# A change to a kernel

A Trainium2 kernel in raw Bass. Each change is traced through the code before it is run; then its result is given, and at the end why.

## The inputs

From the reference program:

~~~python
kernel_name = 'mk_gnn_preln_d2_gnn_r16_6123b6'
~~~

The reference program's inputs, by name, type and shape:

~~~text
x: float32 [3125, 256]
src: int32 [100000]
dst: int32 [100000]
edge_weight: float32 [100000]
L0_gnn_W1: float32 [256, 256]
L0_gnn_b1: float32 [256]
L0_gnn_g1: float32 [256]
L0_gnn_be1: float32 [256]
L0_gnn_W2: float32 [256, 256]
L0_gnn_b2: float32 [256]
L0_gnn_g2: float32 [256]
L0_gnn_be2: float32 [256]
L0_gnn_Wp: float32 [256, 256]
L0_gnn_bp: float32 [256]
L1_gnn_W1: float32 [256, 512]
L1_gnn_attn_l1: float32 [8, 64]
L1_gnn_attn_r1: float32 [8, 64]
L1_gnn_W2: float32 [512, 256]
L1_gnn_attn_l2: float32 [1, 256]
L1_gnn_attn_r2: float32 [1, 256]
~~~

## The kernel

This version passes the check below. Parts that the changes do not touch are left out, as marked.

~~~python
from contextlib import ExitStack
import concourse.bass as bass
from concourse import mybir
F32 = mybir.dt.float32
I32 = mybir.dt.int32
BF16 = mybir.dt.bfloat16
F8 = mybir.dt.float8e4
ALU = mybir.AluOpType
ACT = mybir.ActivationFunctionType
AX = mybir.AxisListType.X
P = 128
N = 3125
NB = 25
NP = NB * P
# ... lines 15 to 25 left out
GW = 20 * P
D = 256
BIG = 1.0e30
EPS = 1e-5
# ... lines 30 to 36 stand in the diff
SB = 16
NSL = 13
SL0 = 8
SW = NSL * P
RB = 3
NPAIR = 392
NHEX = 49
HX = NB * 64
# ... lines 45 to 57 left out
    def inc(self, name=None):
        self.n += 1
        if name is not None:
            self.at[name] = self.n
        return self.sem, 1
    def last(self):
        return self.sem, self.n
# ... lines 65 to 127 left out
for name_ in (["bcast chunks", "bcast chunks 2", "bcast windows", "regs"] + [("slot table", n_) for n_ in range(12)] + ["pas", "counts"]
# ... lines 129 to 131 left out
def program(nc, x, src, dst, ew, w1, b1, g1, be1, w2, b2, g2, be2, wp, bp,
            gw1, al1, ar1, gw2, al2, ar2, out):
    ctx = ExitStack()
    with ctx:
        def sb(name, shape, dt=F32):
            return ctx.enter_context(nc.sbuf_tensor(name, shape, dt))
        def sem(name):
# ... lines 139 to 145 stand in the diff
        tab_d = dram("tab_d", [N1, 3 * P], I32)
        edp_d = dram("edp_d", [EP + 2], I32)
        trlo_d = dram("trlo_d", [16 * NG, P], BF16)
        trhi_d = dram("trhi_d", [16 * NG, P], BF16)
# ... lines 150 to 160 stand in the diff
        mid = sb("mid", [P, 2 * J + 2048])
        negh, negt = mid[:, 0:J], mid[:, J:2 * J]
        ndl = mid[:, 2 * J:2 * J + 1024].rearrange("p (u n) -> p u n", u=2)
        srci = mid[:, 2 * J + 1024:].bitcast(I32).rearrange("p (u n) -> p u n", u=2)
# ... lines 165 to 177 left out
        ones = sb("ones", [P, P])
# ... lines 179 to 183 left out
        pidx = sb("pidx", [P, 1])
        kidx = sb("kidx", [P, 1])
        small = sb("small", [P, 512])
# ... lines 187 to 194 stand in the diff
        rstd = sb("rstd", [P, NB])
        nmr = sb("nmr", [P, NB])
        nmu = sb("nmu", [P, NB])
# ... lines 198 to 200 left out
        den = sb("den", [P, NB, 8])
# ... lines 202 to 212 left out
        ps = ctx.enter_context(nc.psum_tensor("ps", [P, 8 * 512], F32))
        def bank(i):
            return ps[:, 512 * i:512 * (i + 1)]
        pbig = [ps[:, 1024 * i:1024 * (i + 1)] for i in range(3)]
        tp = [bank(4), bank(5)]
        mp = [bank(6), bank(7)]
# ... lines 219 to 221 left out
        def col(ap, w):
            return bc(ap.rearrange("p (k o) -> p k o", o=1), [P, ap.shape[1], w])
        def every(ap, n):
            return bc(ap.rearrange("p (o d) -> p o d", o=1), [P, n, ap.shape[1]])
        a1f = a1[:, :, :].rearrange("p b n -> p (b n)")
        exps_ps = bank(7)[:, 0:128].rearrange("p (q w) -> p q w", q=8)
# ... lines 228 to 233 stand in the diff
        zrow = a3[0:1, 4000:4512]
        last = a3[0:1, 5500:5500 + 3 * P].bitcast(I32)
        junk = a3[:, 4600:4600 + N1]
        srows = a0[:, 0:3 * SW].bitcast(I32).rearrange("p (k w) -> p k w", k=NSL)
        srowf = a0[:, 0:3 * SW].rearrange("p (k w) -> p k w", k=NSL)
        s_int = a0[:, 3 * SW:4 * SW].bitcast(I32)
        s_far = a0[:, 3 * SW:4 * SW]
        s_lo = a0[:, 4 * SW:5 * SW]
        s_hi = a0[:, 5 * SW:6 * SW].bitcast(I32)
        s_code = a0[:, 6 * SW:7 * SW]
        t_lo, t_code = (a4[:, S // 2 * i:S // 2 * (i + 1)].bitcast(BF16) for i in range(2))
# ... lines 245 to 248 left out
        iox = oh[:, :, :, :].rearrange("p a b c -> p (a b c)")[:, 0:P * SG // 2].bitcast(BF16).rearrange("p (d s) -> p d s", s=SG)
        ohr = a0[:, 0:RB * SB * P // 2].bitcast(BF16).rearrange("p (r g d s) -> p r g d s", r=RB, g=SB // SG, s=SG)
        mvr = a0[:, RB * SB * P // 2:RB * SB * (P + 4 * WC) // 2].bitcast(BF16).rearrange("p (r g k d s) -> p r g k d s", r=RB, k=4, g=SB // SG, s=SG)
        stage = a3[:, 0:4 * HX].rearrange("p (u k n) -> p u k n", u=2, k=2)
        piece = [a0[:, PC * u:PC * (u + 1)] for u in range(NPC)]
        asmall = a0[:, PC * NPC:PC * NPC + HX]
        a6 = a0[:, PC * NPC + HX:13000]
# ... lines 256 to 271 left out
        trb = [a4[:, o:o + 448].bitcast(BF16).rearrange("p (g e) -> p g e", e=P) for o in (0, 448)]
        rows2f = a6[:, 0:3072]
        rows2 = rows2f.bitcast(I32).rearrange("p (k u w) -> p k u w", k=4, u=2)
        rf2 = a4[:, 896:1920].rearrange("p (k w) -> p k w", k=4)
        ytw, ytf = a6[:, 0:256], a6[:, 256:512]
# ... lines 277 to 288 stand in the diff
        msmall = a4[:, 0:HX]
        coef = [wts[:, 512 * i:512 * (i + 1)] for i in range(R2)]
        rows_d = [a1f[:, 3200 * i:3200 * (i + 1)] for i in range(2)]
        el2 = a1f[:, 0:J].rearrange("p (j h) -> p j h", h=1)
# ... lines 293 to 304 left out
        elv = a0[:, 0:JH * 8]
        ers = [a0[:, 6400:6400 + JH * 8], a1f[:, JH * 8:2 * JH * 8]]
        fvs = a1f[:, 0:JH * 8]
        ctm = a4[0:8, 0:4 * (P + 1)].rearrange("p (k n) -> p k n", k=4)
        def ysl(slot, K=2):
            return yt[:, :, :].rearrange("p u n -> p (u n)")[:, P * K * slot:P * K * (slot + 1)]
# ... lines 311 to 322 left out
        mx_out, msmall_in, src2_in = (sem(n) for n in ("mx_out", "msmall_in", "src2_in"))
# ... lines 324 to 340 left out
        act_gelu, act_norm, act_keep, act_exp = (sem(n) for n in ("act_gelu", "act_norm", "act_keep", "act_exp"))
        pe_look, pe_carry = sem("pe_look"), sem("pe_carry")
        head_oh, head_mm, head_add, head_mul, head_ex = (sem(n) for n in ("head_oh", "head_mm", "head_add", "head_mul", "head_ex"))
# ... lines 344 to 346 left out
        V = Steps(sem("vector_step"))
# ... lines 348 to 362 left out
        def vector(e):
            regs = [e.alloc_register(f"vb{i}") for i in range(4)]
            def plan(sh, n, top, o, ci, name):
# ... lines 366 to 379 left out
                e.tensor_scalar(nbs, bs, -128.0, None, ALU.mult).then_inc(*V.inc())
                e.tensor_tensor(cs, sio[:, 0:n], bs, ALU.subtract).then_inc(*V.inc())
# ... lines 382 to 385 left out
            def fold(g, at, k, i, n, c, H):
                e.wait_ge(*V.last())
                e.tensor_tensor(ftmp[:, 0:n], g[:, k, 0:n], at[:, i, :], ALU.mult).then_inc(*V.inc())
# ... lines 389 to 414 left out
            for k in range(0, NSL, 2):
                e.tensor_scalar(junk, pbig[0][:, 0:N1], sio[:, k:k + 1], None, ALU.is_le, ALU.add, accum_out=cs[:, k:k + 1]).then_inc(*V.inc())
                e.wait_ge(*V.last())
                e.tensor_copy(smalli[:, k:k + 1], cs[:, k:k + 1]).then_inc(*V.inc(("slot chunks", k)))
                e.wait_ge(*V.last())
            e.wait_ge(pe_prep, PREP["bcast windows"])
            for k in range(4):
                e.wait_ge(*V.last())
                e.tensor_scalar(junk, pbig[1][:, 0:N1], wio[:, k:k + 1], None, ALU.is_lt, ALU.add, accum_out=cw[:, k:k + 1]).then_inc(*V.inc())
            e.wait_ge(*V.last())
            e.wait_ge(act_chunks, 2 * (NSL // 2))
            e.tensor_tensor(vs, sio[:, :], cs, ALU.subtract).then_inc(*V.inc())
            e.tensor_tensor(cw, cw, wio[:, :], ALU.add).then_inc(*V.inc())
            e.wait_ge(*V.last())
            e.tensor_scalar(m4v, vs, -float(WIN), None, ALU.mult).then_inc(*V.inc())
# ... lines 430 to 440 left out
            e.scalar_tensor_tensor(out=vs, in0=vs, scalar=float(W2), in1=bkf, op0=ALU.mult, op1=ALU.add).then_inc(*V.inc("slot numbers"))
# ... lines 442 to 495 left out
            def job(name):
# ... lines 497 to 519 left out
                elif kind == "histogram":
# ... lines 521 to 527 left out
                    e.tensor_tensor(ohh[:, u, 0:jn, :], every(iotab[:, 0:NB], jn), col(hib[:, j0:j0 + jn], NB), ALU.is_equal).then_inc(*V.inc(("histogram", g)))
# ... lines 529 to 534 left out
                elif kind == "kidx":
                    e.tensor_scalar(small[:, 480:483], ioc[:, 1:4], 25.0, None, ALU.mult).then_inc(*V.inc())
# ... lines 537 to 541 left out
                    e.scalar_tensor_tensor(out=kidx[:, :], in0=small[:, 488:489], scalar=-25.0, in1=pidx[:, :],
                                           op0=ALU.mult, op1=ALU.add).then_inc(*V.inc("kidx"))
# ... lines 544 to 554 left out
                elif kind == "neg":
# ... lines 556 to 559 left out
                    elif name[1] == 1:
                        e.wait_ge(*V.last())
                        e.tensor_scalar(negh[:, :], negh[:, :], BIG, -BIG, ALU.mult, ALU.add).then_inc(*V.inc())
                        e.tensor_scalar(negt[:, :], negt[:, :], BIG, -BIG, ALU.mult, ALU.add).then_inc(*V.inc())
# ... lines 564 to 575 left out
                elif kind == "count":
                    if name[1] == 0:
                        e.wait_ge(*V.last())
                        e.memset(cnt, 0.0).then_inc(*V.inc())
                        e.tensor_scalar(small[:, 32:32 + NB], ioc[:, 0:NB], float(P), -0.5, ALU.mult, ALU.add).then_inc(*V.inc("thresholds"))
# ... lines 581 to 583 left out
                elif kind == "counts":
                    e.wait_ge(counts_act, NB - SPLIT)
                    e.wait_ge(*V.last())
                    e.tensor_scalar(small[:, SPLIT:NB], small[:, 64 + SPLIT:64 + NB], float(J), 0.5, ALU.add, ALU.mult).then_inc(*V.inc("counts"))
# ... lines 588 to 591 left out
                elif kind == "turned":
                    w, part = name[1:]
                    o = (slo, shi)[w]
                    if part == 0:
# ... lines 596 to 603 left out
                        e.tensor_copy(o, sti).then_inc(*V.inc(("parts", w)))
# ... lines 605 to 622 left out
                elif kind == "ndl":
                    e.wait_ge(pe_prep, PREP[name])
                    e.tensor_scalar(ndl[:, name[1], :], mp[1][:, :], -1.0, None, ALU.mult).then_inc(*V.inc(name))
# ... lines 626 to 629 left out
            def conv(number, name, o):
# ... lines 631 to 633 left out
                if name == "stats":
# ... lines 635 to 637 left out
                    e.tensor_tensor(h, bank(5)[:, 0:D], vec[:, ib, :], ALU.add).then_inc(*V.inc(("product free", number, o)))
                    e.wait_ge(*V.last())
                    stats(b, h, ("mv", number, o))
                elif name == "gelu":
                    e.wait_ge(scaled, SCALED[number, "stats", o])
                    e.scalar_tensor_tensor(out=h, in0=h, scalar=nmu[:, b:b + 1], in1=vec[:, ib + 1, :], op0=ALU.add, op1=ALU.mult).then_inc(*V.inc())
                    e.wait_ge(*V.last())
                    e.scalar_tensor_tensor(out=h, in0=h, scalar=rstd[:, b:b + 1], in1=vec[:, ib + 2, :],
                                           op0=ALU.mult, op1=ALU.add).then_inc(*V.inc(("h", number, o)))
                elif name == "residual":
                    e.wait_ge(pe_project, o + 1)
                    e.tensor_tensor(xres[:, b, :], xres[:, b, :], bank(6)[:, 0:D], ALU.add).then_inc(*V.inc(("x", o)))
                    e.wait_ge(*V.last())
                    stats(b, xres[:, b, :], ("mv", 3, o))
                elif name == "keep":
                    e.wait_ge(pe_features, o + 1)
                    eb = bank(0)[:, 0:16] if o >= TAILED else bank(6)[:, D:D + 16]
# ... lines 655 to 664 left out
            for t in range(max(CONV1) + 1):
# ... lines 666 to 668 left out
                if t == 4:
                    e.wait_ge(small_in, 16)
                    d = asmall[:, SMALL * (NB - 1):SMALL * NB]
                    e.tensor_tensor(d, d, ident[:, 0:SMALL], ALU.add).then_inc(*V.inc("own rows of the last"))
# ... lines 673 to 676 left out
            e.wait_ge(hist_mm, NG)
            e.tensor_copy(deg[:, :], mp[0][:, 0:NB]).then_inc(*V.inc("deg"))
            e.wait_ge(tr_out, 64)
# ... lines 680 to 686 stand in the diff
                e.wait_ge(*V.last())
                e.tensor_tensor_scan(small[:, 32:32 + NB], ones[:, 0:NB], small[:, 0:NB], 0.0, ALU.mult, ALU.add).then_inc(*V.inc())
                e.wait_ge(*V.last())
                e.tensor_tensor(small[:, 64:64 + NB], small[:, 32:32 + NB], small[:, 0:NB], ALU.subtract).then_inc(*V.inc())
                e.wait_ge(*V.last())
                e.tensor_tensor(small[:, 64:64 + NB], small[:, 64:64 + NB], mp[0][:, 32:32 + NB], ALU.add).then_inc(*V.inc("deg read"))
                e.tensor_scalar(small[:, 96:96 + NB], deg[:, :], 0.0, 1.0e6, ALU.is_equal, ALU.mult).then_inc(*V.inc())
# ... lines 694 to 697 left out
            def one_hots(g):
# ... lines 699 to 702 left out
                e.tensor_scalar(obo[:, u, 0:16 * P], obb[:, u, 0:16 * P], pidx[:, :], None, ALU.is_equal, saturate=False).then_inc(*V.inc())
                e.tensor_scalar(obo[:, u, 16 * P:GW], obb[:, u, 16 * P:GW], kidx[:, :], None, ALU.not_equal, saturate=False).then_inc(*V.inc(("one hots", g)))
            def own_blocks():
                nb = small[:, 0:400].bitcast(BF16).rearrange("p (t h b) -> p t h b", t=4, h=8)
                e.tensor_scalar(nb, bc(ident[:, 0:100].rearrange("p (t o b) -> p t o b", t=4, o=1), [P, 4, 8, NB]),
                                -BIG, None, ALU.mult).then_inc(*V.inc())
# ... lines 709 to 723 left out
            def tables(H, el_sb, r):
# ... lines 725 to 729 left out
                e.tensor_tensor(r, el, tv[0], ALU.subtract).then_inc(*V.inc())
# ... lines 731 to 733 left out
                e.tensor_tensor(r, r, tv[1], ALU.subtract).then_inc(*V.inc())
                e.wait_ge(*V.last())
                e.tensor_copy(tv[2], r).then_inc(*V.inc(("look", H)))
            def found(H, i, to):
# ... lines 738 to 740 left out
                pp = pbig[i % 3 if H == 1 else RING["look", i][0]][:, 0:per * stride].rearrange("p (t w) -> p t w", w=stride)
# ... lines 742 to 744 left out
            def border():
                t = a0[:, 9800:10000].rearrange("p (h b) -> p h b", h=8)
# ... lines 747 to 749 left out
                e.tensor_reduce(bcol[:, :], t, AX, ALU.max).then_inc(*V.inc("border col"))
            def er_sweeps(pause):
# ... lines 752 to 760 left out
                V.at["er col"] = V.n
                MARK["er col"] = SLOT[0]
# ... lines 763 to 769 left out
                e.scalar_tensor_tensor(out=bmax[:, :], in0=bmax[:, :], scalar=0.2, in1=bmax[:, :], op0=ALU.mult, op1=ALU.max).then_inc(*V.inc())
# ... lines 771 to 782 left out
            def leaky(u, c0, c1):
# ... lines 784 to 790 left out
                e.scalar_tensor_tensor(out=o[:, xx:y], in0=o[:, xx:y], scalar=0.2, in1=o[:, xx:y],
                                       op0=ALU.mult, op1=ALU.max).then_inc(*V.inc(("leaky", u)))
# ... lines 793 to 797 left out
            def largest(u, pause, s=0):
# ... lines 799 to 825 left out
                for i, (xx, y) in enumerate(((0, hf), (hf, JH * 8))):
                    e.tensor_tensor(fvs[:, xx:y], o[:, xx:y], fvs[:, xx:y], ALU.subtract).then_inc(*V.inc(("less max", u, i)))
                    yield
                MARK["less max", u] = SLOT[0]
            def first_half():
# ... lines 831 to 866 left out
                e.memset(acc1[:, 0:3136], 0.0).then_inc(*V.inc("acc clear"))
# ... lines 868 to 892 left out
            def source_block(g):
                m = min(16, J - 16 * g)
                e.tensor_tensor(ohh2[SRC_AT[g]][:, 0:m, :], every(iotab[:, 0:NB], m), col(hib2[:, 16 * g:16 * g + m], NB), ALU.is_equal).then_inc(*V.inc())
            def attention2():
                e.memset(mxn, 0.0).then_inc(*V.inc("mxn clear"))
                e.tensor_scalar(els[:, 0, :], elr[:, :, 0], 0.8, None, ALU.mult).then_inc(*V.inc())
                e.tensor_scalar(els[:, 1, :], elr[:, :, 0], 0.2, None, ALU.mult).then_inc(*V.inc("el parts"))
                e.memset(feat2[:, :, D:D + 1], 1.0).then_inc(*V.inc("ones"))
                tables(1, elr[:, :, 0:1], a1f[:, 2000:2000 + NB].rearrange("p (h b) -> p h b", h=1))
                source_block(0)
                for g in range(NG):
# ... lines 904 to 908 left out
                    e.tensor_tensor(picked[:, g % 2, 0:m, :], pbig[g % 3][:, 0:512].rearrange("p (t w) -> p t w", w=32)[:, 0:m, 0:NB], ohh2[SRC_AT[g]][:, 0:m, :],
                                    ALU.mult).then_inc(*V.inc(("found", 1, g)))
# ... lines 911 to 925 left out
                def node_rows(k):
# ... lines 927 to 931 left out
                    e.scalar_tensor_tensor(out=mxn[:, c], in0=mxn[:, c], scalar=0.2, in1=mxn[:, c], op0=ALU.mult, op1=ALU.max).then_inc(*V.inc())
                    e.wait_ge(*V.last())
                    e.tensor_tensor(rn[:, 0, c], er, mxn[:, c], ALU.subtract).then_inc(*V.inc())
                    e.scalar_tensor_tensor(out=rn[:, 1, c], in0=er, scalar=0.2, in1=mxn[:, c], op0=ALU.mult, op1=ALU.subtract).then_inc(*V.inc(("node rows", k)))
                def node_row(k):
                    w = min(512, NP - 512 * k)
                    e.wait_ge(rows2_mm, 2 * NTH2[k])
                    e.tensor_copy(rows_d[1][:, 512 * k:512 * k + w], bank(4 * (k % 2) + 1)[:, 0:w]).then_inc(*V.inc(("row of nodes", k)))
                def argument(t):
# ... lines 941 to 944 left out
                    if hi == 0:
                        e.wait_ge(act_rows, NTH2[i % 7])
                        e.wait_ge(*V("row of nodes", i % 7))
                    e.scalar_tensor_tensor(out=coef[t % R2][:, 0:w], in0=rows_d[0][:, c0:c0 + w], scalar=els[:, 0, hi:hi + 1],
                                           in1=rows_d[1][:, c0:c0 + w], op0=ALU.add, op1=ALU.max).then_inc(*V.inc(("argument", t)))
                def coefficient(t):
                    i, hi = TILES2[t]
                    e.wait_ge(act_coef, t + 1)
                    if i < 0:
                        if hi == 0:
                            e.wait_ge(msmall_in, 16)
                        o, m = coef[t % R2][:, 0:SMALL], msmall[:, SMALL * hi:SMALL * (hi + 1)]
# ... lines 957 to 962 left out
                    e.scalar_tensor_tensor(out=o, in0=o, scalar=2.0, in1=m, op0=ALU.min, op1=ALU.mult).then_inc(*V.inc(("coefficient", t)))
                def output(i):
# ... lines 965 to 972 left out
                    for j in range(n):
                        b = b0 + j
                        e.scalar_tensor_tensor(out=xres[0:p, b, :], in0=acc[:, j, 0:D], scalar=deg[0:p, b:b + 1], in1=xres[0:p, b, :],
                                               op0=ALU.mult, op1=ALU.add).then_inc(*V.inc(("out", i)))
# ... lines 977 to 999 left out
            def add_heads(s):
                e.wait_ge(head_mm, s + 1)
                if s:
                    e.wait_ge(head_add, s)
# ... lines 1004 to 1011 stand in the diff
                if s % 4 == 0:
# ... lines 1013 to 1022 stand in the diff
                        found_b(i)
                SLOT[0] = s
                for _ in range(2 if s < max(AFTER) else 4):
                    next(steps, None)
# ... lines 1027 to 1039 stand in the diff
                    e.tensor_scalar(src2, src2, 7, None, ALU.arith_shift_right).then_inc(*V.inc())
                    e.wait_ge(*V.last())
                    e.tensor_copy(hib2, src2).then_inc(*V.inc())
                    e.wait_ge(*V.last())
                if name == "elu":
                    e.tensor_tensor(blk, blk, col(den[:, b, :], 64), ALU.mult).then_inc(*V.inc())
# ... lines 1046 to 1048 left out
                    e.tensor_scalar(o, blk, 0.0, None, ALU.min).then_inc(*V.inc(("elu", b)))
                    if b >= 6 and b - 6 < len(OWN):
                        source_block(OWN[b - 6])
                elif name == "elu2":
                    e.wait_ge(act_elu, b + 1)
                    e.scalar_tensor_tensor(out=o, in0=blk, scalar=0.0, in1=xx, op0=ALU.max, op1=ALU.add).then_inc(*V.inc(("elu2", b)))
# ... lines 1055 to 1072 left out
        for s_ in range(NS):
            uses += [("slot", s_)] + [("look", i_) for i_ in AFTER.get(s_, ())]
        RING = {use: (n_ % 3, uses[n_ - 3] if n_ >= 3 else None) for n_, use in enumerate(uses)}
        MARK, SLOT = {}, [-1]
        PEC = {name_: n_ + 1 for n_, name_ in enumerate(["er", "er in", ("max", 0), ("max in", 0), ("max", 1), ("max in", 1), "max2", "max2 in"])}
        def scalar(e):
# ... lines 1079 to 1083 left out
            for k in range(1, NSL, 2):
                e.activation(junk_a[:, 0:N1], pbig[2][:, 0:N1], ACT.Sign, bias=sioh[:, k:k + 1], scale=-1.0, accum_out=sgn[:, k:k + 1]).then_inc(*own.inc())
                e.wait_ge(*own.last())
                e.activation(smalli[:, k:k + 1], sgn[:, k:k + 1], ACT.Copy, bias=N1 / 2, scale=0.5).then_inc(act_chunks, 1)
                e.activation(small[:, 128 + k:129 + k], sgn[:, k:k + 1], ACT.Copy, bias=N1 / 2, scale=0.5).then_inc(act_chunks, 1)
            e.wait_ge(x_in[0], 16)
            for b in range(NB):
# ... lines 1091 to 1093 left out
                e.activation(junk_a[:, 0:D], xres[:, b, :], ACT.Copy, accum_out=mv[:, b, 0:1]).then_inc(*own.inc())
            e.wait_ge(*own.last())
            e.activation(nmu[:, :], mv[:, :, 0], ACT.Copy, scale=-1.0 / D).then_inc(act_stat, 1)
# ... lines 1097 to 1101 left out
            for n in range(1, 12, 2):
                kk, i = divmod(n, 3)
                w = min(512, S - 512 * kk)
                e.wait_ge(pe_prep, PREP["slot table", n])
                e.activation((t_lo, t_code, t_w)[i][:, 512 * kk:512 * kk + w], bank((5 + n) % 8)[:, 0:w], ACT.Copy).then_inc(act_table, 1)
# ... lines 1107 to 1113 left out
            for p in range(NPAIR):
# ... lines 1115 to 1119 left out
                pair = bank(p % 8)[:, 0:2 * W2].rearrange("p (w n) -> p w n", w=2)
                o = stage[:, u, :, :].rearrange("p k (h v) -> p k h v", h=NB)[:, :, :, 8 * w:8 * w + 8].rearrange("p k h (w d) -> p w (k h) d", w=2)
                e.reg_alu(ends, ereg[p % 4], 1, ALU.max)
                e.wait_ge(slot_done, ends)
                e.activation(o, pair.rearrange("p w (h d) -> p w h d", h=2 * NB), ACT.Copy).then_inc(window_out, 1)
                e.wait_ge(window_out, p + 1)
                e.activation(pair, bc(mzero[:, :].rearrange("p (a b) -> p a b", a=1), [P, 2, W2]), ACT.Copy).then_inc(window_free, 1)
            def copy_turned(stage_, name, b, y, shift, src_bank):
                n = TURN[stage_, name, b]
                e.wait_ge(pe_turn, n + 1)
                e.activation(y, src_bank[:, 0:y.shape[1]], ACT.Copy, bias=shift).then_inc(act_y, 1)
            for number, steps in ((1, CONV1), (2, CONV2)):
                for t in range(max(steps) + 1):
                    if t % NB == 0 and 0 < t <= STEPS:
                        i = t // NB - 1
                        done = acc_count(number, i)
                        for f in range(2):
# ... lines 1137 to 1139 left out
                            e.activation(yt[:, f, :], bank(2 * (i % 2) + f), ACT.Copy).then_inc(act_acc, 1)
                        if i == 0:
                            e.wait_ge(acc_done, done + 3)
                            e.wait_ge(*V("ys pad"))
                            e.activation(ys[:, :, 0:SMALL], bank(4 if number == 1 else 7)[:, 0:2 * SMALL].rearrange("p (f d) -> p f d", f=2),
                                         ACT.Copy).then_inc(act_acc, 1)
                    for name, o in steps[t]:
# ... lines 1147 to 1163 left out
                            copy_turned(2, name, o, ytf, 0.0, tp[0])
                        elif name == "keep":
                            u = o % 4
                            e.wait_ge(pe_features, o + 1)
# ... lines 1168 to 1176 stand in the diff
                                if name[1] == 0:
                                    e.wait_ge(*V("thresholds"))
                                for b in (SPLIT + 2 * name[1], SPLIT + 2 * name[1] + 1):
                                    if b > SPLIT:
# ... lines 1181 to 1189 left out
            for s in range(NS):
                so = s % 4
                for k in range(2):
# ... lines 1193 to 1198 left out
                    e.activation(oht[:, k, :], iota[:, :], ACT.Abs, bias=ndl[:, k, s:s + 1]).then_inc(*own.inc())
                    e.wait_ge(*own.last())
                    e.activation(oh[:, so, k, :], oht[:, k, :], ACT.Relu, bias=1.0, scale=-1.0).then_inc(head_oh, 1)
                if s == MARK["less max", 1] + 4:
                    exps(1)
            for name, b in HEADS2:
# ... lines 1205 to 1212 left out
                elif name == "keep":
                    pb = bank(PB3[b % 4])
                    e.wait_ge(pe_heads2, b + 1)
                    e.activation(feat2[:, b, 0:D], pb[:, 0:D], ACT.Copy).then_inc(act_heads2, 1)
                    e.activation(elr[:, b, 0:2], pb[:, D:D + 2], ACT.Copy).then_inc(act_heads2, 1)
            def node_row(k):
                w = min(512, NP - 512 * k)
                e.wait_ge(rows2_mm, 2 * NTH2[k] - 1)
                e.activation(rows_d[0][:, 512 * k:512 * k + w], bank(4 * (k % 2))[:, 0:w], ACT.Copy).then_inc(act_rows, 1)
# ... lines 1222 to 1228 left out
        def tensor(e):
# ... lines 1230 to 1236 left out
            for i, r in ((0, thr), (2, thr), (1, vlast)):
                e.matmul(pbig[i][:, 0:512], ones[0:1, :], r[:, 0:512], start=True, stop=True)
                e.matmul(pbig[i][:, 512:N1], ones[0:1, :], r[:, 512:N1], start=True, stop=True).then_inc(pe_prep, 1)
            vs, pf = small[:, 144:144 + NSL], small[:, 176:176 + NSL]
            e.wait_ge(*V("slot numbers"))
            e.transpose(bank(4)[0:NSL, 0:P], vs, ident[:, :])
            e.transpose(bank(4)[0:NSL, P:2 * P], pf, ident[:, :])
            e.transpose(bank(4)[0:4, 2 * P:3 * P], small[:, 192:196], ident[:, :]).then_inc(pe_prep, 1)
            for n in range(12):
                kk, i = divmod(n, 3)
                if n == 0:
                    e.wait_ge(*V("regs"))
                    e.wait_ge(*V("slot sources", 0))
                elif n == 1:
                    e.wait_ge(*V("slot codes", 0))
                elif n == 6:
                    e.wait_ge(*V("slot sources", 1))
                elif n == 7:
                    e.wait_ge(*V("slot codes", 1))
                if n >= 8 and n % 2:
                    e.wait_ge(act_table, (n - 8) // 2 + 1)
                elif n >= 8:
                    e.wait_ge(*V("slot table", n - 8))
# ... lines 1260 to 1263 left out
            e.wait_ge(*V("slot table", 10))
            e.wait_ge(act_table, 6)
            for i in range(8):
                e.matmul(bank(i), ones[0:1, :], zrow, start=True, stop=True).then_inc(window_free, 1)
# ... lines 1268 to 1369 left out
            def job(name):
# ... lines 1371 to 1383 left out
                elif kind == "counts":
                    e.wait_ge(*V("counts"))
                    e.wait_ge(*V("pas"))
                    e.matmul(mp[1][:, 0:NB], ones[:, :], cnt, start=True, stop=True).then_inc(pe_prep, 1)
                elif kind == "turned":
# ... lines 1389 to 1392 left out
                    e.wait_ge(*V("parts", w))
# ... lines 1394 to 1419 left out
            e.matmul(mp[0][:, 0:NB], ones[:, :], deg[:, :], start=True, stop=True).then_inc(pe_prep, 1)
# ... lines 1421 to 1429 left out
            def look(H, i):
# ... lines 1431 to 1436 left out
                b, before = (i % 3, ("look", i - 3) if i >= 3 else None) if H == 1 else RING["look", i]
                pp = pbig[b][:, 0:per * stride].rearrange("p (t w) -> p t w", w=stride)
# ... lines 1439 to 1443 left out
                if before is not None:
                    e.wait_ge(*(V("found", H, before[1]) if before[0] == "look" else (head_add, before[1] + 1)))
# ... lines 1446 to 1452 left out
            def carry(u):
                e.wait_ge(V.sem, V.at["max col", u])
# ... lines 1455 to 1463 left out
            def first_half():
                for i in range(LOOKS_A):
                    look(8, i)
                    if i == MARK["er col"] + 2:
                        e.wait_ge(V.sem, V.at["er col"])
# ... lines 1469 to 1482 left out
            def attention2():
                for i in range(len(LOOKUPS[1])):
                    look(1, i)
                e.wait_ge(*V("max2 col"))
# ... lines 1487 to 1493 left out
                def rows_of_nodes(k):
                    e.wait_ge(*V("node rows", k))
                    for i in range(2):
                        for j in blocks_of(k):
                            m = e.matmul(bank(4 * (k % 2) + i)[:, P * (j - 4 * k):P * (j - 4 * k + 1)], bc(rn[:, i, j:j + 1], [P, P]), ident[:, :],
# ... lines 1499 to 1501 left out
                for t, (i, hi) in enumerate(TILES2):
# ... lines 1503 to 1510 left out
                    for j in range(4 if i >= 0 else 1):
                        p = P if i >= 0 else SMALL
                        m = e.matmul(bank(u + j)[0:p, 0:D + 1], coef[t % R2][:, P * j:P * j + p], feat2[:, hi, :], start=(hi == 0), stop=(hi == NB - 1))
                    m.then_inc(coef_mm, 1)
            first_half()
            for s in range(NS):
                r, so = s % NR, s % 4
                b, before = RING["slot", s]
# ... lines 1519 to 1528 stand in the diff
                if s == MARK["max col", 1]:
                    carry(1)
                if s == MARK["max ct", 1]:
                    carry_in(1)
            e.wait_ge(head_add, NS)
            for name, b in HEADS2:
# ... lines 1535 to 1538 left out
                elif name == "product":
# ... lines 1540 to 1542 left out
                    multiply(bank(PB3[b % 4])[:, 0:D + 2], ysl(b % 2, 4), 4, gw2s, 0, D + 2, pe_heads2)
            e.wait_ge(act_heads2, 2 * NB)
            attention2()
        def gpsimd(e):
# ... lines 1547 to 1560 left out
            e.memset(ones[:, :], 1.0).then_inc(consts, 1)
# ... lines 1562 to 1569 left out
            for k in range(NSL):
                e.wait_ge(*((act_chunks, k + 1) if k % 2 else V("slot chunks", k)))
                e.indirect_dma_start(out=srows[:, k, :], out_offset=None, in_=tab_d,
                                     in_offset=bass.IndirectOffsetOnAxis(ap=smalli[:, k:k + 1], axis=0)).then_inc(srows_in[k >= SL0], 16)
            def scale(b, mark, n=1):
# ... lines 1575 to 1577 left out
                e.tensor_scalar(m, mv[:, b:b + n, 0], -1.0, None, ALU.mult).then_inc(*own.inc())
# ... lines 1579 to 1581 left out
                e.tensor_tensor(q, m, r, ALU.mult).then_inc(scaled, 1)
            for b in range(0, NB, GRP):
                r, m, q = (t[:, b:b + GRP] for t in (rstd, nmu, nmr))
                e.wait_ge(act_stat, b + GRP + 1)
                e.tensor_scalar(r, mv[:, b:b + GRP, 1], 1.0 / D, EPS, ALU.mult, ALU.add).then_inc(*own.inc())
# ... lines 1587 to 1589 left out
                e.tensor_tensor(q, m, r, ALU.mult).then_inc(scaled, 1)
            for t in range(max(CONV1) + 1):
# ... lines 1592 to 1594 left out
                for name in JOBS.get(t, ()):
                    if name == "gather rows2":
                        e.wait_ge(*V("plan2"))
                        e.wait_ge(*V("turned", 1, 2))
                        for k in range(4):
                            e.indirect_dma_start(out=rows2f[:, 768 * k:768 * (k + 1)].bitcast(I32), out_offset=None,
                                                 in_=tab_d.rearrange("(c u) w -> c (u w)", u=2),
                                                 in_offset=bass.IndirectOffsetOnAxis(ap=smalli[:, 67 + k:68 + k], axis=0)).then_inc(rows2_in, 16)
# ... lines 1603 to 1617 left out
            def gather_heads(s):
# ... lines 1619 to 1621 left out
                for k in range(2):
                    e.indirect_dma_start(out=hrows[2 * r + k], out_offset=None, in_=t2,
                                         in_offset=bass.IndirectOffsetOnAxis(ap=srci[:, k, s:s + 1], axis=0)).then_inc(gh_in[r], 16)
# ... lines 1625 to 1627 left out
            e.memset(acc1[:, 3136:6400], 0.0).then_inc(pool_clear, 1)
            e.wait_ge(*V("leaky", 0))
            e.memset(acc1[:, 6400:], 0.0).then_inc(pool_clear, 1)
# ... lines 1631 to 1634 left out
            for n, k in enumerate(ROWS2):
                if n >= 2:
                    e.wait_ge(*V("row of nodes", ROWS2[n - 1]))
# ... lines 1638 to 1640 left out
        def sync(e):
# ... lines 1642 to 1680 left out
            for h in range(NHEX):
                e.wait_ge(window_out, 8 * (h + 1))
                e.dma_start(at_d[h, :, :], stage[:, h % 2, 0, :]).then_inc(at_out[h % 2], 16)
                e.dma_start(mt_d[h, :, :], stage[:, h % 2, 1, :]).then_inc(at_out[h % 2], 16)
# ... lines 1685 to 1698 left out
            for u in range(2):
                e.wait_ge(at_out[u], 32 * len(range(u, NHEX, 2)))
            e.dma_start(asmall, at_d[NHEX - 1, :, :]).then_inc(small_in, 16)
# ... lines 1702 to 1732 left out
            def one_hots_in(g):
# ... lines 1734 to 1736 left out
                e.dma_start(obb[:, u, 0:16 * P], trlo_d[16 * g:16 * g + 16, :].rearrange("j e -> (j e)").rearrange(
                    "(o n) -> o n", o=1).to_broadcast([P, 16 * P])).then_inc(ob_in[u], 16)
                for t in range(4):
                    e.dma_start(obb[25 * t:25 * t + 25, u, 16 * P:GW].rearrange("k (q e) -> k q e", e=P),
# ... lines 1741 to 1749 left out
            for t in range(max(CONV2) + 2):
                if t % 5 == 0 and (STEPS + t) // 5 - 1 + NPC < 2 * DG * 5:
                    piece_load((STEPS + t) // 5 - 1 + NPC)
                if t == 0:
                    e.wait_ge(*V("obb"))
# ... lines 1755 to 1762 left out
                for name, o in CONV2.get(t - 1, ()):
                    if name == "keep":
# ... lines 1765 to 1768 left out
                        e.wait_ge(act_keep, o + 1)
                        e.dma_start(t2[ORDER[o] * P:(ORDER[o] + 1) * P, :], staged[:, o % 4, :]).then_inc(st_out[o % 4], 16)
# ... lines 1771 to 1793 left out
            for s in range(NS):
                q = s % 8
                if s >= 8 and s % 4 == 0:
                    e.wait_ge(head_ex, s // 4 - 1)
# ... lines 1798 to 1803 left out
                if s == EH // CH:
                    e.wait_ge(exs_out, 64)
                c = e.snap(chunk_regs[s % 4], min_val=0, max_val=NC - 1)
                e.dma_start(exb[:, q, :], ex_d[bass.ds(c, 1), :, :].rearrange("o p f -> (o p) f")).then_inc(ex_in[q], 16)
            natural(src2, src, src2_in)
            for u in range(4):
                e.wait_ge(st_out[u], 16 * len(range(u, NB, 4)))
            e.dma_start(msmall, mt_d[NHEX - 1, :, :]).then_inc(msmall_in, 16)
            def mpiece_load(q):
                i, k = divmod(q, 5)
                if q >= NPC:
                    e.wait_ge(*V("coefficient", NB * (i + 1) + 5 * k + 4 - 5 * NPC))
                e.dma_start(mpiece[q % NPC].rearrange("p (x n) -> p x n", x=8),
                            mt_d[8 * i:8 * (i + 1), :, 320 * k:320 * (k + 1)].rearrange("x p n -> p x n")).then_inc(mpiece_in[q % NPC], 16)
            e.wait_ge(head_mm, NS)
            for g in range(3):
                one_hots_back(1, g)
            e.wait_ge(*V("look", 1))
            for g in range(3, NG):
                one_hots_back(1, g)
                if g in (20, 28, 36):
                    mpiece_load((g - 20) // 8)
            e.wait_ge(*V("largest"))
            e.dma_start(halves(mx_d.rearrange("e h -> (e h)")), columns(a1f[:, 1000:1000 + J])).then_inc(mx_out, 16)
# ... lines 1828 to 1867 left out
~~~

## The check

Each version is built for the chip and then run in the instruction-level simulator with its race detector on. The run must end, and the outputs must be finite and agree with the reference within bounds. A version can fail by a data race, a semaphore race, a deadlock, NaN or inf, wrong values, a read of memory that it has not written, or a refusal by the build. The simulator fills memory that was never written with NaN and refuses most reads of bytes that still belong to an earlier tile.

## Change 1, to the kernel above

~~~diff
--- before.py
+++ after.py
@@ -30,7 +30,8 @@
 SPLIT = 13
 GRP = 5
 NR = 10
-W1 = 520
+W1 = 512
+WA = W1 + 24
 OT = {8: 3, 1: 4}
 WIN = 4
 S = 1568
@@ -139,7 +140,7 @@
             return ctx.enter_context(nc.semaphore(name))
         def dram(name, shape, dt=F32):
             return nc.dram_tensor(name, shape, dt).ap()
-        t2 = dram("t2", [NP, 520])
+        t2 = dram("t2", [NP, W1])
         h_d = dram("h_d", [EP, 8])
         ex_d = dram("ex_d", [NC, P, 16])
         mx_d = dram("mx_d", [EP, 1])
@@ -150,11 +151,11 @@
         ot_d = dram("ot_d", [P, NG * GW], F8)
         at_d = dram("at_d", [NHEX, P, HX])
         mt_d = dram("mt_d", [NHEX, P, HX])
-        a0 = sb("a0", [P, 13000])
+        a0 = sb("a0", [P, NB * WA])
         a1 = sb("a1", [P, NB, D])
         xres = sb("xres", [P, NB, D])
         a3 = sb("a3", [P, 6400])
-        a4 = sb("a4", [P, 2080])
+        a4 = sb("a4", [P, 2048])
         a5 = sb("a5", [P, 1792])
         src_n = sb("src_n", [P, J], I32)
         dst_n = sb("dst_n", [P, J], I32)
@@ -187,8 +188,6 @@
         smalli = sb("smalli", [P, 80], I32)
         ends = sb("ends", [1, 2], I32)
         oh = sb("oh", [P, 4, 2, P])
-        oht = sb("oht", [P, 2, P])
-        exb = sb("exb", [P, 8, 16])
         yt = sb("yt", [P, 2, 512])
         stat = sb("stat", [P, NB, 6])
         mv = sb("mv", [P, NB, 2])
@@ -228,6 +227,7 @@
         firstm, lastm = a5[:, 0:J], a5[:, 896:896 + J]
         x2 = a3[:, :].rearrange("p (b n) -> p b n", n=D)
         hb = oh[:, :, :, :].rearrange("p a b c -> p a (b c)")
+        ohs = oh[:, :, :, :].rearrange("p a b c -> p (a b c)").bitcast(BF16)[:, 1::2].rearrange("p (a b c) -> p a b c", a=4, b=2)
         cnt = small[:, 0:NB]
         drow = a3[0:1, 0:N1].bitcast(I32)
         vlast, vint, thr, count1 = a3[0:1, 800:800 + N1], a3[0:1, 1600:1600 + N1].bitcast(I32), a3[0:1, 2400:2400 + N1], a3[0:1, 3200:3200 + N1]
@@ -277,12 +277,17 @@
         temp = a1[:, 0:TB, :]
         obb = a1f[:, TB * D:TB * D + 2560].bitcast(BF16).rearrange("p (u n) -> p u n", u=2)
         obo = a1f[:, TB * D + 2560:TB * D + 3840].bitcast(F8).rearrange("p (u n) -> p u n", u=2)
-        staged = a4[:, 0:2080].rearrange("p (u n) -> p u n", n=520)
+        staged = a4[:, 0:4 * W1].rearrange("p (u n) -> p u n", n=W1)
+        ex3 = a4[:, 544:928].rearrange("p (q k z h) -> p q k z h", q=8, k=2, z=3)
+        ex3b = a4[:, 544:928].bitcast(BF16)[:, 1::2].rearrange("p (q k z h) -> p q k z h", q=8, k=2, z=3)
+        exb = a4[:, 928:1056].rearrange("p (q w) -> p q w", q=8)
+        exbb = a4[:, 928:1056].bitcast(BF16)[:, 1::2].rearrange("p (q w) -> p q w", q=8)
+        oht = a4[:, 1056:1312].rearrange("p (k n) -> p k n", k=2)
         hpair = [a3[:, 2 * W1 * i:2 * W1 * (i + 1)] for i in range(6)] + [wts[:, 2 * W1 * i:2 * W1 * (i + 1)] for i in range(4)]
         hrows = [t[:, W1 * k:W1 * (k + 1)] for t in hpair for k in range(2)]
         foundb = [t.rearrange("p b w -> p (b w)")[:, 0:128] for t in (stat[:, :, :], den[:, :, :])]
         acc1 = a0[:, :]
-        a13 = acc1.rearrange("p (b h w) -> p b h w", h=8, w=65)
+        a13 = acc1.rearrange("p (b w) -> p b w", w=WA)
         etmp = a3[:, 0:4096].rearrange("p (u n) -> p u n", n=512)
         feat2 = a0[:, 0:NB * (D + 1)].rearrange("p (b w) -> p b w", w=D + 1)
         mpiece = [a0[:, 6425:6425 + PC], a0[:, 6425 + PC:6425 + 2 * PC], a3[:, 0:PC]]
@@ -680,7 +685,6 @@
             e.wait_ge(act_gelu, NB)
             e.wait_ge(*V.last())
             e.memset(obb[:, :, 16 * P:GW], 0.0).then_inc(*V.inc("obb"))
-            e.memset(staged.rearrange("p u (h w) -> p (u h) w", w=65)[:, :, 64:65], 1.0).then_inc(*V.inc("stage ones"))
             def ends_of_nodes():
                 e.wait_ge(pe_prep, PREP["deg before"])
                 e.tensor_copy(small[:, 0:NB], mp[0][:, 0:NB]).then_inc(*V.inc())
@@ -1004,8 +1008,8 @@
                 else:
                     e.wait_ge(*V("acc clear"))
                 b = block_of(e, regs, s, br)
-                d = acc1[:, bass.ds(b * W1, W1)].rearrange("p (u w) -> p u w", u=2)
-                e.tensor_tensor(d, d, pbig[RING["slot", s][0]].rearrange("p (u w) -> p u w", u=2)[:, :, 0:260], ALU.add).then_inc(head_add, 1)
+                d = acc1[:, bass.ds(b * WA, WA)]
+                e.tensor_tensor(d, d, pbig[RING["slot", s][0]][:, 0:WA], ALU.add).then_inc(head_add, 1)
             for s in range(NS):
                 r = s % NR
                 e.wait_ge(gh_in[r], 32 * (s // NR + 1))
@@ -1013,10 +1017,19 @@
                     n = min(4, NS - s)
                     for i in range(n):
                         e.wait_ge(ex_in[(s + i) % 8], 16 * (s // 8 + 1))
-                    e.tensor_copy(exps_ps[:, s % 8:s % 8 + n, :], exb[:, s % 8:s % 8 + n, :]).then_inc(head_ex, 1)
+                    q0, q1 = s % 8, s % 8 + n
+                    ex = exb[:, q0:q1, :]
+                    parts = [ex3[:, q0:q1, :, z, :] for z in range(3)]
+                    by_head = lambda t: t.rearrange("p q (k h) -> p q k h", k=2)
+                    e.tensor_tensor(parts[1], by_head(ex), by_head(exbb[:, q0:q1, :]), ALU.subtract).then_inc(*V.inc("second parts"))
+                    e.tensor_copy(parts[0], by_head(ex)).then_inc(*V.inc())
+                    e.tensor_copy(exps_ps[:, q0:q1, :], ex).then_inc(head_ex, 1)
+                    e.wait_ge(*V("second parts"))
+                    e.tensor_tensor(parts[2], parts[1], ex3b[:, q0:q1, :, 1, :], ALU.subtract).then_inc(*V.inc(("parts", s // 4)))
+                    e.wait_ge(*V.last())
                     e.wait_ge(head_ex, s // 4 + 1)
                 bv = hpair[r].rearrange("p (h d) -> p h d", h=16)
-                e.tensor_tensor(bv, bv, col(exps_ps[:, s % 8, :], 65), ALU.mult).then_inc(head_mul, 1)
+                e.tensor_tensor(bv, bv, col(exps_ps[:, s % 8, :], 64), ALU.mult).then_inc(head_mul, 1)
                 if s >= 2:
                     add_heads(s - 2)
                     for i in AFTER.get(s - 2, ()):
@@ -1027,13 +1040,18 @@
             add_heads(NS - 2)
             add_heads(NS - 1)
             e.wait_ge(head_add, NS)
-            e.tensor_scalar(den[:, :, :], a13[:, :, :, 64], 1e-30, None, ALU.max).then_inc(*V.inc())
+            den3 = a13[:, :, W1:WA].rearrange("p b (z h) -> p b z h", z=3)
+            e.tensor_tensor(den[:, :, :], den3[:, :, 0], den3[:, :, 1], ALU.add).then_inc(*V.inc())
+            e.wait_ge(*V.last())
+            e.tensor_tensor(den[:, :, :], den[:, :, :], den3[:, :, 2], ALU.add).then_inc(*V.inc())
+            e.wait_ge(*V.last())
+            e.tensor_scalar(den[:, :, :], den[:, :, :], 1e-30, None, ALU.max).then_inc(*V.inc())
             e.wait_ge(*V.last())
             e.reciprocal(den[:, :, :], den[:, :, :]).then_inc(*V.inc())
             e.wait_ge(*V.last())
             for name, b in HEADS2:
                 u = 2 * (b % 4)
-                blk = a13[:, b, :, 0:64]
+                blk = a13[:, b, 0:W1].rearrange("p (h d) -> p h d", h=8)
                 o, xx = (etmp[:, u + i, :].rearrange("p (h d) -> p h d", h=8) for i in range(2))
                 if name == "elu" and b == 6:
                     e.wait_ge(src2_in, 48)
@@ -1168,9 +1186,8 @@
                             if o >= 4:
                                 e.wait_ge(st_out[u], 16 * (o // 4))
                             elif o == 0:
-                                e.wait_ge(*V("stage ones"))
-                            e.activation(staged[:, u, :].rearrange("p (h w) -> p h w", w=65)[:, :, 0:64],
-                                         bank(7).rearrange("p (h w) -> p h w", w=64), ACT.Copy).then_inc(act_keep, 1)
+                                e.wait_ge(*V("obb"))
+                            e.activation(staged[:, u, :], bank(7), ACT.Copy).then_inc(act_keep, 1)
                     if number == 1:
                         for name in JOBS.get(t, ()):
                             if name[0] == "count":
@@ -1519,10 +1536,13 @@
                 e.wait_ge(head_oh, 2 * s + 2)
                 e.wait_ge(head_mul, s + 1)
                 e.wait_ge(*(V("found", 8, before[1]) if before[0] == "look" else (head_add, before[1] + 1)))
-                for u in range(2):
-                    for k in range(2):
-                        t = e.matmul(pbig[b][:, 512 * u:512 * u + 260], oh[:, so, k, :], hrows[2 * r + k][:, 260 * u:260 * (u + 1)],
-                                     start=(k == 0), stop=(k == 1))
+                if so == 0:
+                    e.wait_ge(*V("parts", s // 4))
+                for k in range(2):
+                    e.matmul(pbig[b][:, 0:W1], oh[:, so, k, :], hrows[2 * r + k], start=(k == 0), stop=(k == 1))
+                for k in range(2):
+                    t = e.matmul(pbig[b][:, W1:WA], ohs[:, so, k, :], ex3b[:, s % 8, k, :, :].rearrange("p z h -> p (z h)"),
+                                 start=(k == 0), stop=(k == 1))
                 t.then_inc(head_mm, 1)
                 for i in AFTER.get(s, ()):
                     look(8, i)
~~~

### Trace

1. Hunks in order.
   - Constants: `W1` goes 520 → 512, and `WA = 536` is new.
   - DRAM `t2` becomes [3200, 512].
   - `a0` becomes 25·536 = 13400 floats and `a4` goes 2080 → 2048. The separate tensors `oht` (256 floats) and `exb` (128 floats) go.
   - `ohs`: the bf16 upper halves of `oh`.
   - `staged` is `a4[:, 0:2048]`. New views of `a4`: `ex3`/`ex3b` 544:928, `exb`/`exbb` 928:1056, `oht` 1056:1312. `a13` gets rows of 536.
   - The "stage ones" memset goes.
   - `add_heads` adds 536 columns from `pbig`.
   - The vector loop builds three exponent parts. The multiply uses width 64.
   - `den` is summed from three parts, and `blk` is re-sliced.
   - Scalar "keep" waits on "obb" and writes 512 columns.
   - Tensor: two fp32 matmuls of 512 columns, two bf16 matmuls of 24, and a wait on `("parts", s // 4)`.

2. Space. `a0` grows by 400 floats; `a4` loses 32, `oht` 256 and `exb` 128. The net is −16 floats, or −64 bytes per partition. Views: 8·2·3·8 = 384 = 928−544, 8·16 = 128, 2·128 = 256. `hpair` needs 6·1024 = 6144 of `a3`'s 6400. All fit.

3. PSUM banks. `pbig[b][:, 0:W1]` is exactly one 2 KiB bank, and `pbig[b][:, W1:WA]` is the first 24 columns of the next. Does the second pair's `start` clear the first pair's bits? The Trainium skill's PSUM page limits the clear to the bank written, and the first pair is already finished. `exps_ps` is in bank 7, while `pbig` spans banks 0 to 5. Closed by the bank arithmetic.

4. Operands. `ohs` takes bf16 index 1, 3, 5..., the high half of each fp32. For 0.0 and 1.0 this is exact. `ex3b` merged as `(z h)`: h steps 2 bf16 elements and z steps 16 = 8·2, so the merge is regular, 24 columns. Both operands are bf16 in SBUF and the output is fp32 PSUM. `exbb` and `ex3b` inputs to `tensor_tensor` are in SBUF; the parts patterns have partition plus three free dims. No illegal operand appears.

5. Arithmetic. `parts[1] = ex − top16(ex)`, `parts[0] = ex`, of which the tensor engine reads only the top 16 bits, and `parts[2] = parts[1] − top16(parts[1])`. The sum of the three top halves recovers almost the full fp32 value. `by_head` splits 16 into k and h, which matches `hrows[2 * r + k]`. The denominator is then `den3[...,0]+den3[...,1]+den3[...,2]`, with a wait between the adds. Values hold.

6. Accumulator. The clears are 0:3136, 3136:6400 and `6400:`. The last is open-ended, so it reaches 13400, and block 24 ends at 25·536 = 13400. In bounds and cleared.

7. Order of the parts. At s = 0 the vector engine issues subtract, copy, copy (`head_ex` 1), waits for "second parts", then writes `parts[2]` as `("parts", 0)`. Tensor at `so == 0` waits for that, and it covers slots 0..3. At s = 8, q 0..3 are rewritten. By then `add_heads(5)` has waited for `head_mm` ≥ 6, so the matmuls of slots 0..3 are done. Can the last group stick? `s // 4` exists for each tensor wait, and the vector emits the parts before that group's first multiply. No cycle.

8. Reload of `exb`. At s = 8 sync waits for `head_ex` ≥ 1. The exb-reading subtract is issued before the copy that increments, on VectorE, whose queue is strict FIFO by the skill. The old wait still covers these readers as printed.

9. Now the other tenants of `a4`, since three live buffers moved in. `ctm` is `a4[0:8, 0:516]`, below 544, so it is clear of them. `trb` 0:896 and `rf2` 896:1920 belong to the plan and one-hot phase. `staged` 0:2048 belongs to conv 2. The waits before the first `exb` load and first `oht` write (lines 1771 to 1793, 1798 to 1803 and 1193 to 1198) are left out, so that handover is not judged.

10. `msmall = a4[:, 0:HX]`, with `HX = NB * 64 = 1600`. It covers `ex3` (544:928), `exb` (928:1056) and `oht` (1056:1312) entirely. Who writes it, and when? Sync, straight after its slot loop:
    - `e.dma_start(exb[:, q, :], ...)` for s = NS−1;
    - `natural(src2, src, src2_in)`;
    - `e.wait_ge(st_out[u], 16 * len(range(u, NB, 4)))`;
    - `e.dma_start(msmall, mt_d[NHEX - 1, :, :])`.
    
    The `st_out` waits cover the stores out of `staged`, which was the old reason. They completed for rows that the gathers depend on, long before this point. The wait `e.wait_ge(head_mm, NS)` stands after the `msmall` issue.

11. Does anything earlier on sync imply the slots are finished? The loop's printed gate is `e.wait_ge(head_ex, s // 4 - 1)`. For the last group that asks only for the group two back to be copied. So when sync leaves the loop, vector may still have two groups, up to eight slots, to read from `exb`. Tensor still has to read `ex3b` for them, and scalar still writes and reads `oht` for slots near NS−1.

12. Is the last `exb` load itself ordered before the `msmall` load? Both are DMAs from sync, with `ex_in[q]` incremented by the first and never waited for by sync in the printed lines. The Trainium skill's DMA page says two DMAs on the same queue are not ordered; only a wait on the completion semaphore orders them. So two writes to `a4[:, 928:1056]` are also unordered.

13. Could `natural` wait for the head phase? Its body is left out. Its printed call passes only destination, source and completion semaphore. Nothing printed there waits for `head_mul`, `head_mm` or `head_oh`. Before the change, `exb` and `oht` were tensors of their own and `a4` only had `staged` and `ctm` to protect, so the missing wait is tied to this diff.

14. Remaining places. The removed "stage ones" wait is replaced by `V("obb")`, the memset just before it on the same engine. With 512 columns all written by the activation, no byte of a row in `t2` is left unwritten. `mpiece` begins at 6425 in `a0` and is loaded after `head_mm` reaches NS and later marks; its use is unchanged.

15. Weighing. Arithmetic, banks, shapes and semaphores hold. The fault is the `msmall` load, 1600 columns of `a4` issued behind only `st_out`, over `exb`, `ex3` and `oht` while the last slots still use them. The unordered accesses exist on every schedule, and the detector should meet them before any corrupted exponent reaches an output. The forecast is a data race. The residual doubt is an unseen wait inside `natural`.

Verdict before the run: it fails with a data race (chance of passing: 9 in 100).

### Result

The version deadlocked.

~~~text
DeadlockException: Deadlock detected!
simulate(): machine quiescent with 14 timeline(s) still parked — deadlock:
  Core 0: DVE waits for PE, PE waits for DVE.
  Core 0: DVE is stuck at I-1246 (EventSemaphore, just before kernel.py:616): pe_prep (Sem179) is 18 and must be >= 19. PE I-31486 (Matmult, kernel.py:1414) would add 1, but comes 4 instructions after I-31482, where PE is stuck; 10 more instructions would add to it.
  Core 0: PE is stuck at I-31482 (EventSemaphore, just before kernel.py:1414): vector_step (Sem214) is 671 an
~~~

## Trying a fix

VectorE stands at `pe_prep` 18, needing 19. TensorE, which would supply it, stands at a `vector_step` wait; that semaphore reads 671 and the message is cut before the needed count. The "turned" job marks `V.inc(("parts", w))`, and TensorE's job waits for `V("parts", w)`, with w 0 or 1. Change 1 also marks `("parts", s // 4)`. `inc` overwrites `at[name]`, so at least one early TensorE wait looks up the count of a slot-phase group that VectorE cannot reach first. A repair needs a key of its own for the slot groups. "second parts" is also reused, but is waited for at once on the same engine. Beyond the deadlock, steps 10 to 12 name the `msmall` overlap: its load must follow `head_mm` NS. The handover left open in step 9 is likely unguarded too: `exb` and `oht` start inside `staged`, so `st_out` should be waited for before both slot loops.

~~~diff
--- before.py
+++ after.py
@@ -1026,5 +1026,5 @@
                     e.tensor_copy(exps_ps[:, q0:q1, :], ex).then_inc(head_ex, 1)
                     e.wait_ge(*V("second parts"))
-                    e.tensor_tensor(parts[2], parts[1], ex3b[:, q0:q1, :, 1, :], ALU.subtract).then_inc(*V.inc(("parts", s // 4)))
+                    e.tensor_tensor(parts[2], parts[1], ex3b[:, q0:q1, :, 1, :], ALU.subtract).then_inc(*V.inc(("exponent parts", s // 4)))
                     e.wait_ge(*V.last())
                     e.wait_ge(head_ex, s // 4 + 1)
@@ -1205,4 +1205,6 @@
                     e.activation(fvs[:, xx:y], fvs[:, xx:y], ACT.Exp).then_inc(act_exp, 1)
             exps(0)
+            for u in range(4):
+                e.wait_ge(st_out[u], 16 * len(range(u, NB, 4)))
             for s in range(NS):
                 so = s % 4
@@ -1538,5 +1540,5 @@
                 e.wait_ge(*(V("found", 8, before[1]) if before[0] == "look" else (head_add, before[1] + 1)))
                 if so == 0:
-                    e.wait_ge(*V("parts", s // 4))
+                    e.wait_ge(*V("exponent parts", s // 4))
                 for k in range(2):
                     e.matmul(pbig[b][:, 0:W1], oh[:, so, k, :], hrows[2 * r + k], start=(k == 0), stop=(k == 1))
@@ -1812,4 +1814,6 @@
                 one_hots_back(8, g)
             e.wait_ge(exs_out, 32)
+            for u in range(4):
+                e.wait_ge(st_out[u], 16 * len(range(u, NB, 4)))
             for s in range(NS):
                 q = s % 8
@@ -1827,7 +1831,4 @@
                 e.dma_start(exb[:, q, :], ex_d[bass.ds(c, 1), :, :].rearrange("o p f -> (o p) f")).then_inc(ex_in[q], 16)
             natural(src2, src, src2_in)
-            for u in range(4):
-                e.wait_ge(st_out[u], 16 * len(range(u, NB, 4)))
-            e.dma_start(msmall, mt_d[NHEX - 1, :, :]).then_inc(msmall_in, 16)
             def mpiece_load(q):
                 i, k = divmod(q, 5)
@@ -1837,4 +1838,5 @@
                             mt_d[8 * i:8 * (i + 1), :, 320 * k:320 * (k + 1)].rearrange("x p n -> p x n")).then_inc(mpiece_in[q % NPC], 16)
             e.wait_ge(head_mm, NS)
+            e.dma_start(msmall, mt_d[NHEX - 1, :, :]).then_inc(msmall_in, 16)
             for g in range(3):
                 one_hots_back(1, g)
~~~

Distinct keys return the "turned" waits to their old counts. `head_mm` at NS follows every read of `ex3b`, `exb` and `oht`, so the moved `msmall` load cannot meet them, and its reader still waits for `msmall_in`. The earlier `st_out` waits count stores already issued in conv 2, so they add no cycle. The main remaining risk is `ctm`, which now reaches four columns into the second `staged` slot under left-out waits. Space and semaphore increments are unchanged. Chance of passing: 72 in 100.

The patched version passed the check.

The run confirms that separate keys remove the deadlock; the patched version was not run on a chip. The moved `msmall` load closes the overlap that the printed waits leave open, but no run tested it alone. The `st_out` waits before the sync and scalar slot loops guess at left-out lines and may add more order than needed.

## Why change 1 failed

The rule is that the last write wins. It comes from the code: `inc` does `self.at[name] = self.n`, and the tensor program resolves names against the final counts. Before the change the printed lines recorded the key `("parts", w)` in the "turned" job alone, so its wait found the early count. A chip would hang too (not run): both streams hold mutually unsatisfiable waits, which the Trainium skill's page on debugging hangs lists as a cause.

The trace in hindsight. Step 7 went wrong. It said that `("parts", s // 4)` exists for each tensor wait and ended "No cycle", looking only at the new pair. It assumed that the name was new, although the lines that already used it were printed. The claim in step 15 that semaphores hold is false as well.

Steps 10 to 13 named a second fault, the `msmall` load gated by `st_out`. The first run stopped before that point, so it neither confirms nor refutes it. The patched version issues the load after `e.wait_ge(head_mm, NS)`, and the last matmuls wait for `head_oh`, `head_mul` and the parts. Step 15 ranked this race first because the earlier deadlock was missed. The sums in steps 2, 4 and 11 recount correctly.

To carry over. When a change adds a named step to a table that keeps only the last count per name, search the whole kernel for that name, and evaluate tuple keys such as `("parts", w)` and `("parts", s // 4)` to see whether they coincide.
